# A change to a kernel

A Trainium2 kernel in Tile for eight cores. Each change is traced through the code before it is run; then its result is given, and at the end why.

## The inputs

The reference program's inputs, by name, type and shape, before any split over the cores:

~~~text
L0_attn_x: bfloat16 [4, 1024, 128]
L0_attn_ln_g: bfloat16 [128]
L0_attn_ln_b: bfloat16 [128]
L0_attn_Wq: bfloat16 [128, 128]
L0_attn_bq: bfloat16 [128]
L0_attn_Wk: bfloat16 [128, 128]
L0_attn_bk: bfloat16 [128]
L0_attn_Wv: bfloat16 [128, 128]
L0_attn_bv: bfloat16 [128]
L0_ffn_g_shared: bfloat16 [128]
L0_ffn_W1_s: bfloat16 [2, 128, 512]
L0_ffn_b1_s: bfloat16 [2, 512]
L0_ffn_W2_s: bfloat16 [2, 512, 128]
L0_ffn_b2_s: bfloat16 [2, 128]
L0_ffn_g_routed: bfloat16 [128]
L0_ffn_W1_r: bfloat16 [8, 128, 512]
L0_ffn_b1_r: bfloat16 [8, 512]
L0_ffn_W2_r: bfloat16 [8, 512, 128]
L0_ffn_b2_r: bfloat16 [8, 128]
L0_ffn_centroids: bfloat16 [128, 8]
~~~

## The kernel

This version passes the check below.

~~~python
import concourse.bass as bass
from concourse import mybir
from concourse.masks import make_identity
F32 = mybir.dt.float32
FR = mybir.dt.float32r
BF16 = mybir.dt.bfloat16
I32 = mybir.dt.int32
U32 = mybir.dt.uint32
ALU = mybir.AluOpType
AF = mybir.ActivationFunctionType
AX = mybir.AxisListType
G = 4
SCALE = 1.0 / (8.0 ** 0.5)
L_LO, L_HI = 2.0 ** -60, 2.0 ** 100
EPS = 1e-5
RMS_EPS = 1.1920928955078125e-07
E_CONST = 2.718281828459045
def input_shard_spec():
    return {"L0_attn_x": (("core_a", "core_b"), None, None)}
def flat(ap):
    return ap.rearrange("p a b -> p (a b)")
def kernel(tc, ins, outs):
    nc = tc.nc
    with (
        tc.sbuf_pool(name="const", bufs=1) as cp,
        tc.sbuf_pool(name="work", bufs=1) as wp,
        tc.psum_pool(name="ps", bufs=1) as pp,
    ):
        with tc.manual_schedule():
            _body(tc, nc, ins, outs[0], cp, wp, pp)
def _body(tc, nc, ins, out, cp, wp, pp):
    x = ins["L0_attn_x"][0]
    pid = nc.partition_id()
    half = pid & 1
    DV, PO, AC, PE = nc.vector, nc.gpsimd, nc.scalar, nc.tensor
    x_sb = cp.tile([128, 8, 128], BF16, name="x_sb")
    xo_sb = cp.tile([128, 4, 128], BF16, name="xo_sb")
    wq_raw = cp.tile([128, 128], BF16, name="wq_raw")
    wk_raw = cp.tile([128, 128], BF16, name="wk_raw")
    wv = cp.tile([128, 128], BF16, name="wv")
    brow_raw = cp.tile([1, 2, 128], BF16, name="brow_raw")
    colb = cp.tile([128, 4], BF16, name="colb")
    g0b = cp.tile([128, 2], BF16, name="g0b")
    bv_bc = cp.tile([128, 128], BF16, name="bv_bc")
    w1 = cp.tile([128, 10, 512], BF16, name="w1")
    w1z = cp.tile([128, 10, 512], BF16, name="w1z")
    w1p = cp.tile([128, 10, 512], BF16, name="w1p")
    w2 = cp.tile([128, 10, 4, 128], BF16, name="w2")
    b2 = cp.tile([10, 128], BF16, name="b2")
    cent_b = cp.tile([128, 8], BF16, name="cent_b")
    xr = x.rearrange("(t p) d -> p t d", p=128)
    nc.sync.dma_start(out=x_sb[:, 0:4, :], in_=xr[:, 0:4, :])
    nc.scalar.dma_start(out=x_sb[:, 4:8, :], in_=xr[:, 4:8, :])
    AC.preload_act_table_set("natural_log_exp_and_others")
    sy = nc.sync.dma_start
    sy(out=wk_raw[:], in_=ins["L0_attn_Wk"][:, :])
    sy(out=wq_raw[:], in_=ins["L0_attn_Wq"][:, :])
    sy(out=colb[:, 0:1], in_=ins["L0_attn_ln_g"][:, None])
    sy(out=colb[:, 1:2], in_=ins["L0_attn_ln_b"][:, None])
    sy(out=brow_raw[:, 0, :], in_=ins["L0_attn_bq"][None, :])
    sy(out=brow_raw[:, 1, :], in_=ins["L0_attn_bk"][None, :])
    sy(out=wv[:], in_=ins["L0_attn_Wv"][:, :])
    sy(out=bv_bc[:], in_=ins["L0_attn_bv"][None, :].broadcast_to([128, 128]))
    sy(out=colb[:, 2:3], in_=ins["L0_ffn_g_shared"][:, None])
    sy(out=colb[:, 3:4], in_=ins["L0_ffn_g_routed"][:, None])
    sy(out=g0b[:, 0:1], in_=ins["L0_ffn_g_shared"][None, 0:1].broadcast_to([128, 1]))
    sy(out=g0b[:, 1:2], in_=ins["L0_ffn_g_routed"][None, 0:1].broadcast_to([128, 1]))
    for nm, lo, hi in (("s", 0, 2), ("r", 2, 10)):
        a = ins["L0_ffn_W1_" + nm]
        sy(out=w1[:, lo:hi, :], in_=a.rearrange("e c h -> c e h"))
        sy(out=w1z[:, lo:hi, :], in_=a.rearrange("e c h -> c e h")[0:1, :, :].broadcast_to([128, hi - lo, 512]))
    sy(
        out=xo_sb[:],
        in_=x[bass.ds(half * 512, 512), :].rearrange("(t p) d -> p t d", p=128),
    )
    sy(out=w2[:, 0:2, :, :], in_=ins["L0_ffn_W2_s"].rearrange("e (a p) c -> p e a c", p=128))
    sy(out=w2[:, 2:10, :, :], in_=ins["L0_ffn_W2_r"].rearrange("e (a p) c -> p e a c", p=128))
    sy(out=b2[0:8, :], in_=ins["L0_ffn_b2_r"][:, :])
    sy(out=b2[8:10, :], in_=ins["L0_ffn_b2_s"][:, :])
    sy(out=cent_b[:], in_=ins["L0_ffn_centroids"][:, :])
    idb = cp.tile([128, 128], BF16, name="idb")
    idf = cp.tile([128, 128], F32, name="idf")
    idr = cp.tile([128, 128], FR, name="idr")
    wqp = cp.tile([128, 16, 32], FR, name="wqp")
    wkp = cp.tile([128, 16, 32], FR, name="wkp")
    wvr = cp.tile([128, 128], FR, name="wvr")
    brow = cp.tile([1, 2, 16, 32], BF16, name="brow")
    ones = cp.tile([1, 2], BF16, name="ones")
    col = cp.tile([128, 4], F32, name="col")
    g0f = cp.tile([128, 2], F32, name="g0f")
    qkb = cp.tile([128, 2, 4], F32, name="qkb")
    vaug = cp.tile([128, 8, 16, 32], BF16, name="vaug")
    lall = cp.tile([128, 2, 4, 2, 4], F32, name="lall")
    iota8 = cp.tile([128, 2, 8], F32, name="iota8")
    iota8i = cp.tile([128, 2, 8], I32, name="iota8i")
    expc = cp.tile([128, 16], F32, name="expc")
    mhalf = cp.tile([128, 2], F32, name="mhalf")
    ones2 = cp.tile([128, 2], F32, name="ones2")
    qp = cp.tile([128, G, 512], FR, name="qp")
    kp = cp.tile([128, G, 1024], FR, name="kp")
    xnT = cp.tile([128, 1024], FR, name="xnT")
    y_tok = cp.tile([128, 4, 128], F32, name="y_tok")
    flag = cp.tile([1, 1], I32, name="flag")
    DV.memset(ones[:], 1.0)
    DV.memset(brow[:], 0.0)
    DV.memset(brow[:, 1, :, 8:9], 1.0)
    make_identity(nc, idb[:])
    PO.memset(wkp[:].bitcast(F32), 0.0)
    PO.memset(wqp[:].bitcast(F32), 0.0)
    make_identity(nc, idf[:])
    PO.memset(vaug[:, :, :, 9:32], 0.0)
    PO.memset(vaug[:, :, :, 8:9], 1.0)
    PO.memset(expc[:], E_CONST)
    PO.memset(ones2[:], 1.0)
    PO.memset(mhalf[:], -0.5)
    PO.iota(iota8i[:], pattern=[[0, 2], [1, 8]], base=0, channel_multiplier=0)
    PO.tensor_copy(iota8[:], iota8i[:])
    z = wp.tile([128, 8, 128], FR, name="z")
    st1 = wp.tile([128, 8, 6], F32, name="st1")
    mv1 = wp.tile([128, 8, 2], F32, name="mv1")
    r1 = wp.tile([128, 8], F32, name="r1")
    nmr = wp.tile([128, 8], F32, name="nmr")
    for hh in range(2):
        sl = slice(4 * hh, 4 * hh + 4)
        for t in range(4 * hh, 4 * hh + 4):
            DV.bn_stats(st1[:, t, :], x_sb[:, t, :])
        for t in range(4 * hh, 4 * hh + 4):
            DV.bn_aggr(mv1[:, t, :], st1[:, t, :])
        DV.tensor_scalar(r1[:, sl], mv1[:, sl, 1], 1.0 + EPS, EPS * EPS, ALU.mult, ALU.add)
        AC.activation(r1[:, sl], r1[:, sl], AF.Ln)
        AC.activation(r1[:, sl], r1[:, sl], AF.Exp, scale=-0.5)
        if hh == 0:
            DV.tensor_copy(idr[:], idb[:])
            DV.tensor_copy(wkp[:, :, 0:8], wk_raw[:].rearrange("p (h d) -> p h d", d=8))
            DV.scalar_tensor_tensor(nmr[:, 0:4], mv1[:, 0:4, 0], -1.0, r1[:, 0:4], ALU.mult, ALU.mult)
    for t in range(4):
        AC.activation(z[:, t, :], x_sb[:, t, :], AF.Identity, scale=r1[:, t : t + 1], bias=nmr[:, t : t + 1])
    DV.tensor_copy(wqp[:, :, 0:8], wq_raw[:].rearrange("p (h d) -> p h d", d=8))
    for t in range(4, 8):
        DV.tensor_scalar(z[:, t, :], x_sb[:, t, :], mv1[:, t, 0:1], r1[:, t : t + 1], ALU.subtract, ALU.mult)
    DV.tensor_copy(col[:, 0:2], colb[:, 0:2])
    for i in (1, 0):
        DV.tensor_copy(brow[:, i, :, 0:8], brow_raw[:, i, :].rearrange("p (h d) -> p h d", d=8))
    def stile():
        return pp.tile([128, 3, 512], F32, name="s", tag="s", bufs=2)
    def mtile(dt=F32):
        return pp.tile([128, 512 * 4 // mybir.dt.size(dt)], dt, name="m", tag="m", bufs=1)
    def ytile():
        return pp.tile([128, 512], F32, name="y", tag="y", bufs=1)
    tx = stile()
    for t in range(8):
        PE.matmul(tx[:, t // 4, (t % 4) * 128 : (t % 4) * 128 + 128], lhsT=z[:, t, :], rhs=idr[:], start=True, stop=True)
    AC.activation(xnT[:, 0:512], tx[:, 0, :], AF.Identity, scale=col[:, 0:1], bias=col[:, 1:2])
    DV.tensor_scalar(xnT[:, 512:1024], tx[:, 1, :], col[:, 0:1], col[:, 1:2], ALU.mult, ALU.add)
    bq = mtile()
    for i in range(2):
        for g in range(G):
            c = 2 * (4 * i + g)
            PE.matmul(bq[:, c : c + 2], lhsT=flat(brow[:, i, 4 * g : 4 * g + 4, :]), rhs=ones[:], start=True, stop=True)
    DV.tensor_copy(
        qkb[:].rearrange("p i g -> p (i g)"), bq[:, 0:16].rearrange("p (k two) -> p k two", two=2)[:, :, 0]
    )
    def project(ps, g, i, lo, n, eng):
        wpad = (wqp, wkp)[i]
        dst = (qp, kp)[i][:, g, lo : lo + n]
        rhs = xnT[:, bass.ds(half * 512 + lo, n)] if i == 0 else xnT[:, lo : lo + n]
        PE.matmul(ps, lhsT=flat(wpad[:, 4 * g : 4 * g + 4, :]), rhs=rhs, start=True, stop=True)
        b = qkb[:, i, g : g + 1]
        if eng is AC:
            AC.activation(dst, ps, AF.Identity, bias=b)
        else:
            DV.tensor_scalar(dst, ps, b, None, ALU.add)
    def values(k):
        vp = mtile()
        for u in range(4):
            t = 4 * k + u
            PE.matmul(vp[:, u * 128 : u * 128 + 128], lhsT=xnT[:, t * 128 : t * 128 + 128], rhs=wvr[:], start=True, stop=True)
        for u in range(0, 4, 2):
            t = 4 * k + u
            DV.tensor_tensor(
                vaug[:, t : t + 2, :, 0:8],
                vp[:, u * 128 : u * 128 + 256].rearrange("p (u h d) -> p u h d", u=2, d=8),
                bv_bc[:].rearrange("p (h d) -> p h d", d=8).unsqueeze(1).broadcast_to([128, 2, 16, 8]),
                ALU.add,
            )
    items = [(hf, g, k, j) for hf in range(2) for g in range(G) for k in range(4) for j in range(4)]
    steps = []
    for hf in range(2):
        own = items[64 * hf : 64 * hf + 64]
        steps += [own[i : i + 3] for i in range(0, 64, 3)]
    NA = len(steps) // 2
    NS = len(steps)
    ptile = {}
    yt = {}
    def scores(i):
        s = stile()
        n = len(steps[i])
        for u in range(2):
            for c, (hf, g, k, j) in enumerate(steps[i]):
                kt = 2 * k + u
                PE.matmul(
                    s[:, c, u * 256 : u * 256 + 256],
                    lhsT=kp[32 * j : 32 * j + 32, g, kt * 128 : kt * 128 + 128],
                    rhs=qp[32 * j : 32 * j + 32, g, hf * 256 : hf * 256 + 256],
                    start=True,
                    stop=True,
                    tile_position=(32 * j, 0),
                )
        p = wp.tile([128, 3, 512], BF16, name="p", tag="p", bufs=5)
        AC.activation(p[:, :n, :], s[:, :n, :], AF.Exp, scale=SCALE)
        for c, it in enumerate(steps[i]):
            ptile[it] = (i, p, c)
    def av(batch):
        for u in range(2):
            for it in batch:
                hf, g, k, j = it
                _, p, c = ptile[it]
                kt = 2 * k + u
                if kt == 0 and j == 0:
                    yt[hf, g] = ytile()
                PE.matmul(
                    yt[hf, g][32 * j : 32 * j + 32, 0:256],
                    lhsT=vaug[:, kt, 4 * g + j, :],
                    rhs=p[:, c, u * 256 : u * 256 + 256],
                    start=(kt == 0),
                    stop=(kt == 7),
                    tile_position=(0, 32 * j),
                )
    def finish_a(hf, g):
        yT = wp.tile([128, 256], F32, name="yT", tag="yT", bufs=2)
        DV.tensor_copy(yT[:], yt[hf, g][:, 0:256])
        yt[hf, g] = yT
    def finish_b(hf, g):
        yT = yt[hf, g]
        tp = mtile()
        for t in range(2):
            PE.transpose(tp[:, t * 128 : t * 128 + 128], yT[:, t * 128 : t * 128 + 128], idf[:])
        tv = tp[:, 0:256].rearrange("p (t j r) -> p t j r", t=2, r=32)
        lv = lall[:, hf, g, :, :]
        rc = wp.tile([128, 2, 4], F32, name="rc", tag="rc", bufs=2)
        DV.reciprocal(rc[:], tv[:, :, :, 8])
        dst = y_tok[:, 2 * hf : 2 * hf + 2, 32 * g : 32 * g + 32]
        DV.tensor_tensor(
            dst.rearrange("p t (j d) -> p t j d", d=8),
            tv[:, :, :, 0:8],
            rc[:].unsqueeze(3).broadcast_to([128, 2, 4, 8]),
            ALU.mult,
        )
        DV.tensor_copy(lv, tv[:, :, :, 8])
        DV.tensor_tensor(dst, dst, xo_sb[:, 2 * hf : 2 * hf + 2, 32 * g : 32 * g + 32], ALU.add)
    def verdict():
        lf = lall[:].rearrange("p a b c d -> p (a b c d)")
        m = wp.tile([128, 64], F32, name="gm")
        mn = wp.tile([128, 1], F32, name="gmn")
        DV.tensor_single_scalar(m[:], lf, L_LO, ALU.is_ge)
        DV.scalar_tensor_tensor(m[:], lf, L_HI, m[:], ALU.is_le, ALU.mult)
        DV.tensor_reduce(mn[:], m[:], AX.X, ALU.min)
        tot = mtile()
        PE.matmul(tot[0:1, 0:2], lhsT=mn[:], rhs=ones2[:], start=True, stop=True)
        DV.tensor_single_scalar(flag[:], tot[0:1, 0:1], 127.5, ALU.is_ge)
    g0w = [False]
    def fold(e):
        k = 0 if e < 2 else 1
        if not g0w[0]:
            g0w[0] = True
            DV.tensor_copy(col[:, 2:4], colb[:, 2:4])
            DV.tensor_copy(g0f[:], g0b[:])
        DV.tensor_scalar(w1z[:, e, :], w1z[:, e, :], g0f[:, k : k + 1], None, ALU.mult)
        DV.scalar_tensor_tensor(
            w1p[:, e, :], w1[:, e, :], col[:, 2 + k : 3 + k], w1z[:, e, :], ALU.mult, ALU.subtract
        )
        if e == 9:
            sy(out=w1p[0:1, 0:2, :], in_=ins["L0_ffn_b1_s"][None, :, :])
            sy(out=w1p[0:1, 2:10, :], in_=ins["L0_ffn_b1_r"][None, :, :])
    def row_max():
        mx = wp.tile([128, 4, 16], F32, name="mx")
        for t in range(4):
            for h in range(16):
                g, j = h // 4, h % 4
                s = stile()
                for c in range(2):
                    PE.matmul(
                        s[:, c, :],
                        lhsT=qp[32 * j : 32 * j + 32, g, t * 128 : t * 128 + 128],
                        rhs=kp[32 * j : 32 * j + 32, g, c * 512 : c * 512 + 512],
                        start=True, stop=True, tile_position=(32 * j, 0),
                    )
                DV.tensor_reduce(mx[:, t, h : h + 1], s[:, 0:2, :], AX.XY, ALU.max, negate=True)
        aug = wp.tile([128, 4, 16, 32], F32, name="aug")
        DV.memset(aug[:], 0.0)
        DV.tensor_copy(aug[:, :, :, 8], mx[:])
        for t in range(4):
            for g in range(G):
                a = mtile()
                PE.transpose(a[:, 0:128], flat(aug[:, t, 4 * g : 4 * g + 4, :]), idf[:])
                d = qp[:, g, t * 128 : t * 128 + 128]
                DV.tensor_tensor(d, d, a[:, 0:128], ALU.add)
    mv2 = wp.tile([128, 4, 2], F32, name="mv2")
    rr = wp.tile([128, 2, 2, 2], F32, name="rr")
    rrv = wp.tile([128, 2, 2, 2], F32, name="rrv")
    un = wp.tile([128, 4, 128], F32, name="un")
    uhT = wp.tile([128, 512], BF16, name="uhT")
    ulT = wp.tile([128, 512], BF16, name="ulT")
    u1T = wp.tile([128, 512], BF16, name="u1T")
    gt = wp.tile([128, 4, 8], F32, name="gt")
    gT = wp.tile([10, 512], BF16, name="gT")
    acc = wp.tile([128, 4, 128], F32, name="acc")
    ob = wp.tile([128, 4, 128], BF16, name="ob")
    hA = wp.tile([128, 10, 4, 256], BF16, name="hA")
    def ln2(hf):
        st = wp.tile([128, 2, 6], F32, name="st2", tag="st2", bufs=2)
        for t in range(2):
            DV.bn_stats(st[:, t, :], y_tok[:, 2 * hf + t, :])
        for t in range(2):
            DV.bn_aggr(mv2[:, 2 * hf + t, :], st[:, t, :])
        var = mv2[:, 2 * hf : 2 * hf + 2, 1]
        DV.tensor_scalar(rrv[:, hf, 1, :], var, 1.0 + RMS_EPS, RMS_EPS * EPS, ALU.mult, ALU.add)
        DV.tensor_scalar(rrv[:, hf, 0, :], var, EPS, None, ALU.add)
        PO.tensor_tensor(rr[:, hf, 1, :], rrv[:, hf, 1, :], mhalf[:], ALU.pow)
        for t in range(2):
            tt = 2 * hf + t
            DV.tensor_scalar(
                un[:, tt, :], y_tok[:, tt, :], mv2[:, tt, 0:1], rr[:, hf, 1, t : t + 1], ALU.subtract, ALU.mult
            )
        PO.tensor_tensor(rr[:, hf, 0, :], rrv[:, hf, 0, :], mhalf[:], ALU.pow)
    def u_transpose(hf):
        up = mtile()
        for t in range(2):
            PE.transpose(up[:, t * 128 : t * 128 + 128], un[:, 2 * hf + t, :], idf[:])
        hs = slice(256 * hf, 256 * hf + 256)
        DV.tensor_copy(uhT[:, hs], up[:, 0:256])
        DV.tensor_copy(u1T[:, hs], uhT[:, hs])
        DV.memset(u1T[0:1, hs], 1.0)
        DV.tensor_tensor(ulT[:, hs], up[:, 0:256], uhT[:, hs], ALU.subtract)
    def router(hf):
        lgt = mtile()
        lg = lgt[:, 0:16].rearrange("p (t e) -> p t e", e=8)
        for t in range(2):
            ts = slice((2 * hf + t) * 128, (2 * hf + t) * 128 + 128)
            PE.matmul(lg[:, t, :], lhsT=uhT[:, ts], rhs=cent_b[:], start=True, stop=False)
            PE.matmul(lg[:, t, :], lhsT=ulT[:, ts], rhs=cent_b[:], start=False, stop=True)
        def w(name, shape, dt=F32):
            return wp.tile(shape, dt, name=name, tag=name, bufs=2)
        r2i = w("r2i", [128, 2])
        DV.reciprocal(r2i[:], rr[:, hf, 1, :])
        DV.scalar_tensor_tensor(r2i[:], r2i[:], -1.0, rr[:, hf, 0, :], ALU.mult, ALU.mult)
        sc = w("sc", [128, 2, 8])
        DV.tensor_tensor(sc[:], lg, r2i[:].unsqueeze(2).broadcast_to([128, 2, 8]), ALU.mult)
        PO.tensor_tensor(sc[:], expc[:].rearrange("p (t e) -> p t e", e=8), sc[:], ALU.pow)
        DV.tensor_scalar(sc[:], sc[:], 1.0, None, ALU.add)
        DV.reciprocal(sc[:], sc[:])
        ssum = w("ssum", [128, 2])
        DV.tensor_reduce(ssum[:], sc[:], AX.X, ALU.add)
        DV.reciprocal(ssum[:], ssum[:])
        m8 = w("m8", [128, 2, 8])
        i8 = w("i8", [128, 2, 8], U32)
        for t in range(2):
            DV.max(m8[:, t, :], sc[:, t, :])
        for t in range(2):
            DV.max_index(i8[:, t, :], m8[:, t, :], sc[:, t, :])
        i2 = w("i2", [128, 2, 2])
        DV.tensor_copy(i2[:], i8[:, :, 0:2])
        ma = w("ma", [128, 2, 8])
        mb = w("mb", [128, 2, 8])
        DV.tensor_tensor(ma[:], iota8[:], i2[:, :, 0:1].broadcast_to([128, 2, 8]), ALU.is_equal)
        DV.tensor_tensor(mb[:], iota8[:], i2[:, :, 1:2].broadcast_to([128, 2, 8]), ALU.is_equal)
        DV.tensor_tensor(ma[:], ma[:], mb[:], ALU.add)
        gth = gt[:, 2 * hf : 2 * hf + 2, :]
        DV.tensor_tensor(sc[:], sc[:], ssum[:].unsqueeze(2).broadcast_to([128, 2, 8]), ALU.mult)
        DV.tensor_tensor(gth, sc[:], ma[:], ALU.mult)
        gb = w("gb", [128, 2, 10], BF16)
        DV.memset(gb[:], 1.0)
        DV.tensor_copy(gb[:, :, 0:8], gth)
        gp = mtile(BF16)
        for t in range(2):
            PE.transpose(gp[0:10, t * 128 : t * 128 + 128], gb[:, t, :], idb[:])
        DV.tensor_copy(gT[:, 256 * hf : 256 * hf + 256], gp[0:10, 0:256])
    def residual(hf):
        for t in range(2 * hf, 2 * hf + 2):
            DV.tensor_scalar(
                acc[:, t, :], y_tok[:, t, :], mv2[:, t, 0:1], rr[:, hf, 0, t - 2 * hf : t - 2 * hf + 1],
                ALU.subtract, ALU.mult,
            )
        tt = slice(2 * hf, 2 * hf + 2)
        DV.tensor_tensor(acc[:, tt, :], acc[:, tt, :], y_tok[:, tt, :], ALU.add)
    def up_a(e, a):
        hp = mtile()
        for u in range(2):
            PE.matmul(
                hp[:, u * 256 : u * 256 + 256], lhsT=w1p[:, e, (a + u) * 128 : (a + u) * 128 + 128], rhs=u1T[:, 0:256],
                start=True, stop=True,
            )
        DV.tensor_copy(hA[:, e, a : a + 2, :], hp[:].rearrange("p (u t) -> p u t", u=2))
    oflip = [0]
    def otile():
        oflip[0] ^= 1
        return mtile() if oflip[0] else ytile()
    def shared_mm(ov, h, t):
        for e in (0, 1):
            for a in range(4):
                PE.matmul(ov, lhsT=h(e, a), rhs=w2[:, e, a, :], start=(e == 0 and a == 0), stop=False)
        PE.matmul(ov, lhsT=gT[:, t * 128 : t * 128 + 128], rhs=b2[:], start=False, stop=True)
    def routed_mm(ov, h, e):
        for a in range(4):
            PE.matmul(ov, lhsT=h(e, a), rhs=w2[:, e, a, :], start=(a == 0), stop=(a == 3))
    def combine(ov, e, t):
        dst = ob if e == 9 else acc
        DV.scalar_tensor_tensor(dst[:, t, :], ov, gt[:, t, e - 2 : e - 1], acc[:, t, :], ALU.mult, ALU.add)
    pj = stile()
    project(pj[:, 0, :], 0, 1, 0, 512, DV)
    project(pj[:, 2, :], 0, 0, 0, 512, AC)
    project(pj[:, 1, :], 0, 1, 512, 512, DV)
    DV.tensor_copy(wvr[:], wv[:])
    EG = 7
    hTA = [cp.tile([128, 4, 256], BF16, name=f"hTA{e}") for e in range(10)]
    def front(first):
        tasks = {}
        def at(i, f):
            tasks.setdefault(i, []).append(f)
        if first:
            at(0, lambda: values(0))
            at(1, lambda: values(1))
            for n, (g, i, lo) in enumerate([(g, i, lo) for g in range(1, G) for i, lo in ((0, 0), (1, 0), (1, 512))]):
                at(2 + n + (n // 3), lambda g=g, i=i, lo=lo: project(mtile()[:], g, i, lo, 512, DV))
            for e in range(10):
                at(4 + e * 3 // 2, lambda e=e: fold(e))
        b0 = NA + 3
        at(b0, lambda: ln2(0))
        at(b0 + 1, lambda: u_transpose(0))
        ups = [(e, a) for e in range(EG) for a in (0, 2)]
        for n, (e, a) in enumerate(ups):
            at(b0 + 2 + n, lambda e=e, a=a: up_a(e, a))
        at(b0 + 3, lambda: router(0))
        at(b0 + 6, lambda: residual(0))
        queue = []
        fin = []
        def avs(i, most):
            done = 0
            batch = []
            while queue and ptile[queue[0]][0] <= i - 2 and done < most:
                it = queue.pop(0)
                batch.append(it)
                done += 1
                if it[2] == 3 and it[3] == 3:
                    av(batch)
                    finish_a(it[0], it[1])
                    fin.append(it[0:2])
                    return
            av(batch)
        for i in range(NS):
            scores(i)
            queue.extend(steps[i])
            pend = fin[:]
            fin.clear()
            avs(i, 5)
            for f in pend:
                finish_b(*f)
            for f in tasks.pop(i, ()):
                f()
        for i in sorted(tasks):
            for f in tasks[i]:
                f()
        while queue or fin:
            pend = fin[:]
            fin.clear()
            avs(NS + 8, 16)
            for f in pend:
                finish_b(*f)
        for e in range(4):
            AC.activation(hTA[e][:], hA[:, e, :, :], AF.Gelu)
        ln2(1)
        verdict()
        u_transpose(1)
    front(True)
    ok = nc.values_load(flag[0:1, 0:1], min_val=0, max_val=1)
    with tc.If(ok == 0, preferred_fallthrough_block=False):
        row_max()
        front(False)
    ev = [cp.tile([128, 8, n * 128], BF16, name=f"ev{k}") for k, n in enumerate((2, 1, 1))]
    with tc.collective(replica_groups=[list(range(8))], shared_outs=[v[:] for v in ev], sems=3) as cc:
        def send(k, tiles):
            src = ob[:, tiles[0] : tiles[-1] + 1, :].rearrange("p t c -> p (t c)")
            cc.remote_dma_broadcast_einops(ev[k][:], src, remote_sem=cc.sems[k], repeat="R p f -> S p R f")
        def down_a(e):
            o = otile()
            for t in range(2):
                ov = o[:, t * 128 : t * 128 + 128]
                def h(ee, a, t=t):
                    return hTA[ee][:, a, t * 128 : t * 128 + 128]
                if e == 1:
                    shared_mm(ov, h, t)
                else:
                    routed_mm(ov, h, e)
            if e == 1:
                DV.tensor_tensor(
                    acc[:, 0:2, :], acc[:, 0:2, :], o[:, 0:256].rearrange("p (t c) -> p t c", c=128), ALU.add
                )
            else:
                for t in range(2):
                    combine(o[:, t * 128 : t * 128 + 128], e, t)
        hpA = {}
        def up_direct(e):
            hpA[e] = stile()
            for a in range(4):
                PE.matmul(
                    hpA[e][:, a // 2, (a % 2) * 256 : (a % 2) * 256 + 256],
                    lhsT=w1p[:, e, a * 128 : a * 128 + 128], rhs=u1T[:, 0:256], start=True, stop=True,
                )
        groups = [(0, 1, 2), (3, 4, 5), (6, 7, 8), (9,)]
        jobs = [(t, es) for t in (2, 3) for es in groups]
        hpB, hB = {}, {}
        def up_b(n):
            t, es = jobs[n]
            hpB[n] = stile()
            for c, e in enumerate(es):
                for a in range(4):
                    PE.matmul(
                        hpB[n][:, c, a * 128 : a * 128 + 128],
                        lhsT=w1p[:, e, a * 128 : a * 128 + 128],
                        rhs=u1T[:, t * 128 : t * 128 + 128],
                        start=True, stop=True,
                    )
        def gelu_b(n):
            t, es = jobs[n]
            hs = wp.tile([128, 3, 512], BF16, name="hTB", tag="hTB", bufs=4)
            AC.activation(hs[:, 0 : len(es), :], hpB[n][:, 0 : len(es), :], AF.Gelu)
            for c, e in enumerate(es):
                hB[t, e] = hs[:, c, :]
        def down_b(n):
            t, es = jobs[n]
            o = otile()
            def h(e, a):
                return hB[t, e][:, a * 128 : a * 128 + 128]
            for c, e in enumerate(es):
                ov = o[:, c * 128 : c * 128 + 128]
                if e == 1:
                    shared_mm(ov, h, t)
                elif e > 1:
                    routed_mm(ov, h, e)
            for c, e in enumerate(es):
                ov = o[:, c * 128 : c * 128 + 128]
                if e == 1:
                    DV.tensor_tensor(acc[:, t, :], acc[:, t, :], ov, ALU.add)
                elif e > 1:
                    combine(ov, e, t)
        up_direct(7)
        up_direct(8)
        for e in range(4, EG):
            AC.activation(hTA[e][:], hA[:, e, :, :], AF.Gelu)
        for e in range(EG, 10):
            if e == 9:
                up_direct(9)
            AC.activation(hTA[e][:].rearrange("p a t -> p (a t)"), hpA[e][:, 0:2, :].rearrange("p b c -> p (b c)"), AF.Gelu)
            if e == 8:
                up_b(0)
            if e == 7:
                for k in (1, 2, 3):
                    down_a(k)
                router(1)
                residual(1)
                down_a(4)
                down_a(5)
                down_a(6)
            down_a(e)
        up_b(1)
        send(0, (0, 1))
        for n in range(len(jobs)):
            gelu_b(n)
            if n + 2 < len(jobs):
                up_b(n + 2)
            down_b(n)
            if n == 3:
                send(1, (2,))
        send(2, (3,))
        for k in range(3):
            cc.wait_inc(cc.sems[k], 16, acquire=[ev[k][:]])
    ov = out[:, :, :].flatten().rearrange("(r t p d) -> p r t d", t=4, p=128, d=128)
    for k, n, t in ((0, 0, 0), (0, 1, 1), (1, 0, 2), (2, 0, 3)):
        eng = (nc.sync, nc.scalar)[t % 2]
        eng.dma_start(out=ov[:, :, t, :], in_=ev[k][:, :, n * 128 : n * 128 + 128])
~~~

## The check

Each version is built for the chip and then run in the instruction-level simulator with its race detector on. The run must end, and the outputs must be finite and agree with the reference within bounds. A version can fail by a data race, a semaphore race, a deadlock, NaN or inf, wrong values, a read of memory that it has not written, or a refusal by the build. The simulator fills memory that was never written with NaN and refuses most reads of bytes that still belong to an earlier tile. Tile gives a tile its slot at its first write; tiles of one tag take their slots in the order in which the code first writes them, while other ready work may be reordered; a deadlock over slots is found when the kernel is built.

## Change 1, to the kernel above

~~~diff
--- before.py
+++ after.py
@@ -10,6 +10,8 @@
 AF = mybir.ActivationFunctionType
 AX = mybir.AxisListType
 G = 4
+WARM = 10
+FILL = 256
 SCALE = 1.0 / (8.0 ** 0.5)
 L_LO, L_HI = 2.0 ** -60, 2.0 ** 100
 EPS = 1e-5
@@ -101,6 +103,8 @@
     xnT = cp.tile([128, 1024], FR, name="xnT")
     y_tok = cp.tile([128, 4, 128], F32, name="y_tok")
     flag = cp.tile([1, 1], I32, name="flag")
+    warm = cp.tile([128, 512], BF16, name="warm")
+    DV.memset(warm[:], 0.0)
     DV.memset(ones[:], 1.0)
     DV.memset(brow[:], 0.0)
     DV.memset(brow[:, 1, :, 8:9], 1.0)
@@ -133,8 +137,10 @@
             DV.tensor_copy(idr[:], idb[:])
             DV.tensor_copy(wkp[:, :, 0:8], wk_raw[:].rearrange("p (h d) -> p h d", d=8))
             DV.scalar_tensor_tensor(nmr[:, 0:4], mv1[:, 0:4, 0], -1.0, r1[:, 0:4], ALU.mult, ALU.mult)
-    for t in range(4):
-        AC.activation(z[:, t, :], x_sb[:, t, :], AF.Identity, scale=r1[:, t : t + 1], bias=nmr[:, t : t + 1])
+            for t in range(4):
+                AC.activation(
+                    z[:, t, :], x_sb[:, t, :], AF.Identity, scale=r1[:, t : t + 1], bias=nmr[:, t : t + 1]
+                )
     DV.tensor_copy(wqp[:, :, 0:8], wq_raw[:].rearrange("p (h d) -> p h d", d=8))
     for t in range(4, 8):
         DV.tensor_scalar(z[:, t, :], x_sb[:, t, :], mv1[:, t, 0:1], r1[:, t : t + 1], ALU.subtract, ALU.mult)
@@ -147,16 +153,19 @@
         return pp.tile([128, 512 * 4 // mybir.dt.size(dt)], dt, name="m", tag="m", bufs=1)
     def ytile():
         return pp.tile([128, 512], F32, name="y", tag="y", bufs=1)
+    wps = stile()
+    for _ in range(WARM):
+        PE.matmul(wps[:, 0, :], lhsT=warm[:, 0:128], rhs=warm[:], start=True, stop=True)
     tx = stile()
     for t in range(8):
         PE.matmul(tx[:, t // 4, (t % 4) * 128 : (t % 4) * 128 + 128], lhsT=z[:, t, :], rhs=idr[:], start=True, stop=True)
-    AC.activation(xnT[:, 0:512], tx[:, 0, :], AF.Identity, scale=col[:, 0:1], bias=col[:, 1:2])
-    DV.tensor_scalar(xnT[:, 512:1024], tx[:, 1, :], col[:, 0:1], col[:, 1:2], ALU.mult, ALU.add)
     bq = mtile()
     for i in range(2):
         for g in range(G):
             c = 2 * (4 * i + g)
             PE.matmul(bq[:, c : c + 2], lhsT=flat(brow[:, i, 4 * g : 4 * g + 4, :]), rhs=ones[:], start=True, stop=True)
+    AC.activation(xnT[:, 0:512], tx[:, 0, :], AF.Identity, scale=col[:, 0:1], bias=col[:, 1:2])
+    DV.tensor_scalar(xnT[:, 512:1024], tx[:, 1, :], col[:, 0:1], col[:, 1:2], ALU.mult, ALU.add)
     DV.tensor_copy(
         qkb[:].rearrange("p i g -> p (i g)"), bq[:, 0:16].rearrange("p (k two) -> p k two", two=2)[:, :, 0]
     )
@@ -195,6 +204,8 @@
     def scores(i):
         s = stile()
         n = len(steps[i])
+        if FILL:
+            PE.matmul(s[:, 0, 0:FILL], lhsT=warm[:, 0:128], rhs=warm[:, 0:FILL], start=True, stop=True)
         for u in range(2):
             for c, (hf, g, k, j) in enumerate(steps[i]):
                 kt = 2 * k + u
@@ -248,13 +259,17 @@
         )
         DV.tensor_copy(lv, tv[:, :, :, 8])
         DV.tensor_tensor(dst, dst, xo_sb[:, 2 * hf : 2 * hf + 2, 32 * g : 32 * g + 32], ALU.add)
-    def verdict():
+    vd = {}
+    def verdict_a():
         lf = lall[:].rearrange("p a b c d -> p (a b c d)")
         m = wp.tile([128, 64], F32, name="gm")
         mn = wp.tile([128, 1], F32, name="gmn")
         DV.tensor_single_scalar(m[:], lf, L_LO, ALU.is_ge)
         DV.scalar_tensor_tensor(m[:], lf, L_HI, m[:], ALU.is_le, ALU.mult)
         DV.tensor_reduce(mn[:], m[:], AX.X, ALU.min)
+        vd[0] = mn
+    def verdict_b():
+        mn = vd[0]
         tot = mtile()
         PE.matmul(tot[0:1, 0:2], lhsT=mn[:], rhs=ones2[:], start=True, stop=True)
         DV.tensor_single_scalar(flag[:], tot[0:1, 0:1], 127.5, ALU.is_ge)
@@ -317,12 +332,13 @@
         DV.tensor_scalar(rrv[:, hf, 1, :], var, 1.0 + RMS_EPS, RMS_EPS * EPS, ALU.mult, ALU.add)
         DV.tensor_scalar(rrv[:, hf, 0, :], var, EPS, None, ALU.add)
         PO.tensor_tensor(rr[:, hf, 1, :], rrv[:, hf, 1, :], mhalf[:], ALU.pow)
+        PO.tensor_tensor(rr[:, hf, 0, :], rrv[:, hf, 0, :], mhalf[:], ALU.pow)
+    def ln2_b(hf):
         for t in range(2):
             tt = 2 * hf + t
             DV.tensor_scalar(
                 un[:, tt, :], y_tok[:, tt, :], mv2[:, tt, 0:1], rr[:, hf, 1, t : t + 1], ALU.subtract, ALU.mult
             )
-        PO.tensor_tensor(rr[:, hf, 0, :], rrv[:, hf, 0, :], mhalf[:], ALU.pow)
     def u_transpose(hf):
         up = mtile()
         for t in range(2):
@@ -332,7 +348,8 @@
         DV.tensor_copy(u1T[:, hs], uhT[:, hs])
         DV.memset(u1T[0:1, hs], 1.0)
         DV.tensor_tensor(ulT[:, hs], up[:, 0:256], uhT[:, hs], ALU.subtract)
-    def router(hf):
+    rt = {}
+    def router1(hf):
         lgt = mtile()
         lg = lgt[:, 0:16].rearrange("p (t e) -> p t e", e=8)
         for t in range(2):
@@ -347,6 +364,9 @@
         sc = w("sc", [128, 2, 8])
         DV.tensor_tensor(sc[:], lg, r2i[:].unsqueeze(2).broadcast_to([128, 2, 8]), ALU.mult)
         PO.tensor_tensor(sc[:], expc[:].rearrange("p (t e) -> p t e", e=8), sc[:], ALU.pow)
+        rt[hf] = (w, sc)
+    def router2(hf):
+        w, sc = rt[hf]
         DV.tensor_scalar(sc[:], sc[:], 1.0, None, ALU.add)
         DV.reciprocal(sc[:], sc[:])
         ssum = w("ssum", [128, 2])
@@ -371,18 +391,21 @@
         gb = w("gb", [128, 2, 10], BF16)
         DV.memset(gb[:], 1.0)
         DV.tensor_copy(gb[:, :, 0:8], gth)
+        rt[hf] = gb
+    def router3(hf):
+        gb = rt[hf]
         gp = mtile(BF16)
         for t in range(2):
             PE.transpose(gp[0:10, t * 128 : t * 128 + 128], gb[:, t, :], idb[:])
         DV.tensor_copy(gT[:, 256 * hf : 256 * hf + 256], gp[0:10, 0:256])
     def residual(hf):
         for t in range(2 * hf, 2 * hf + 2):
-            DV.tensor_scalar(
+            PO.tensor_scalar(
                 acc[:, t, :], y_tok[:, t, :], mv2[:, t, 0:1], rr[:, hf, 0, t - 2 * hf : t - 2 * hf + 1],
                 ALU.subtract, ALU.mult,
             )
         tt = slice(2 * hf, 2 * hf + 2)
-        DV.tensor_tensor(acc[:, tt, :], acc[:, tt, :], y_tok[:, tt, :], ALU.add)
+        PO.tensor_tensor(acc[:, tt, :], acc[:, tt, :], y_tok[:, tt, :], ALU.add)
     def up_a(e, a):
         hp = mtile()
         for u in range(2):
@@ -407,9 +430,9 @@
         dst = ob if e == 9 else acc
         DV.scalar_tensor_tensor(dst[:, t, :], ov, gt[:, t, e - 2 : e - 1], acc[:, t, :], ALU.mult, ALU.add)
     pj = stile()
-    project(pj[:, 0, :], 0, 1, 0, 512, DV)
-    project(pj[:, 2, :], 0, 0, 0, 512, AC)
-    project(pj[:, 1, :], 0, 1, 512, 512, DV)
+    project(pj[:, 0, 0:256], 0, 1, 0, 256, DV)
+    project(pj[:, 1, 0:256], 0, 0, 0, 256, AC)
+    project(pj[:, 2, 0:256], 0, 1, 256, 256, DV)
     DV.tensor_copy(wvr[:], wv[:])
     EG = 7
     hTA = [cp.tile([128, 4, 256], BF16, name=f"hTA{e}") for e in range(10)]
@@ -419,19 +442,23 @@
             tasks.setdefault(i, []).append(f)
         if first:
             at(0, lambda: values(0))
+            at(0, lambda: project(mtile()[:], 0, 1, 512, 512, DV))
             at(1, lambda: values(1))
+            at(3, lambda: project(mtile()[:, 0:256], 0, 0, 256, 256, DV))
             for n, (g, i, lo) in enumerate([(g, i, lo) for g in range(1, G) for i, lo in ((0, 0), (1, 0), (1, 512))]):
                 at(2 + n + (n // 3), lambda g=g, i=i, lo=lo: project(mtile()[:], g, i, lo, 512, DV))
             for e in range(10):
                 at(4 + e * 3 // 2, lambda e=e: fold(e))
         b0 = NA + 3
-        at(b0, lambda: ln2(0))
+        at(b0, lambda: (ln2(0), ln2_b(0)))
         at(b0 + 1, lambda: u_transpose(0))
         ups = [(e, a) for e in range(EG) for a in (0, 2)]
         for n, (e, a) in enumerate(ups):
             at(b0 + 2 + n, lambda e=e, a=a: up_a(e, a))
-        at(b0 + 3, lambda: router(0))
-        at(b0 + 6, lambda: residual(0))
+        at(b0 + 3, lambda: router1(0))
+        at(b0 + 4, lambda: residual(0))
+        at(b0 + 7, lambda: router2(0))
+        at(b0 + 10, lambda: router3(0))
         queue = []
         fin = []
         def avs(i, most):
@@ -466,11 +493,32 @@
             avs(NS + 8, 16)
             for f in pend:
                 finish_b(*f)
-        for e in range(4):
+        for e in range(5):
             AC.activation(hTA[e][:], hA[:, e, :, :], AF.Gelu)
         ln2(1)
-        verdict()
+        verdict_a()
+        down_a(1)
+        ln2_b(1)
         u_transpose(1)
+        verdict_b()
+        down_a(2)
+        router1(1)
+        down_a(3)
+    def down_a(e):
+        o = otile()
+        for t in range(2):
+            ov = o[:, t * 128 : t * 128 + 128]
+            def h(ee, a, t=t):
+                return hTA[ee][:, a, t * 128 : t * 128 + 128]
+            if e == 1:
+                shared_mm(ov, h, t)
+            else:
+                routed_mm(ov, h, e)
+        if e == 1:
+            DV.tensor_tensor(acc[:, 0:2, :], acc[:, 0:2, :], o[:, 0:256].rearrange("p (t c) -> p t c", c=128), ALU.add)
+        else:
+            for t in range(2):
+                combine(o[:, t * 128 : t * 128 + 128], e, t)
     front(True)
     ok = nc.values_load(flag[0:1, 0:1], min_val=0, max_val=1)
     with tc.If(ok == 0, preferred_fallthrough_block=False):
@@ -481,23 +529,6 @@
         def send(k, tiles):
             src = ob[:, tiles[0] : tiles[-1] + 1, :].rearrange("p t c -> p (t c)")
             cc.remote_dma_broadcast_einops(ev[k][:], src, remote_sem=cc.sems[k], repeat="R p f -> S p R f")
-        def down_a(e):
-            o = otile()
-            for t in range(2):
-                ov = o[:, t * 128 : t * 128 + 128]
-                def h(ee, a, t=t):
-                    return hTA[ee][:, a, t * 128 : t * 128 + 128]
-                if e == 1:
-                    shared_mm(ov, h, t)
-                else:
-                    routed_mm(ov, h, e)
-            if e == 1:
-                DV.tensor_tensor(
-                    acc[:, 0:2, :], acc[:, 0:2, :], o[:, 0:256].rearrange("p (t c) -> p t c", c=128), ALU.add
-                )
-            else:
-                for t in range(2):
-                    combine(o[:, t * 128 : t * 128 + 128], e, t)
         hpA = {}
         def up_direct(e):
             hpA[e] = stile()
@@ -545,22 +576,23 @@
                     combine(ov, e, t)
         up_direct(7)
         up_direct(8)
-        for e in range(4, EG):
+        for e in range(5, EG):
             AC.activation(hTA[e][:], hA[:, e, :, :], AF.Gelu)
+        down_a(4)
+        router2(1)
+        down_a(5)
+        residual(1)
         for e in range(EG, 10):
             if e == 9:
                 up_direct(9)
-            AC.activation(hTA[e][:].rearrange("p a t -> p (a t)"), hpA[e][:, 0:2, :].rearrange("p b c -> p (b c)"), AF.Gelu)
+            AC.activation(
+                hTA[e][:].rearrange("p a t -> p (a t)"), hpA[e][:, 0:2, :].rearrange("p b c -> p (b c)"), AF.Gelu
+            )
+            if e == 7:
+                down_a(6)
+                router3(1)
             if e == 8:
                 up_b(0)
-            if e == 7:
-                for k in (1, 2, 3):
-                    down_a(k)
-                router(1)
-                residual(1)
-                down_a(4)
-                down_a(5)
-                down_a(6)
             down_a(e)
         up_b(1)
         send(0, (0, 1))
~~~

### Trace

1. The diff in order.
   - `WARM`, `FILL` and a `warm` tile (1024 bytes per partition) with its DV memset.
   - The four `z` activations move inside `hh == 0`.
   - `wps = stile()` takes ten matmuls, and `bq` moves ahead of the `xnT` writes.
   - `scores` gets a fill matmul into `s[:, 0, 0:256]`.
   - `verdict` splits through `vd`, `ln2` gains `ln2_b`, and `router` splits in three through the dict `rt`.
   - `residual` moves to PO.
   - The first projections shrink to 256 columns, and two further projections become tasks at 0 and 3.
   - Tasks at `b0` onward move.
   - The tail of `front` gains a fifth Gelu, `down_a(1)` to `down_a(3)` and `router1(1)`.
   - `down_a` moves up.
   - After the `If`, `router2(1)`, `residual(1)`, `router3(1)` and `down_a(4)` to `down_a(6)` are reordered.

2. Warm-up. `DV.memset(warm[:], 0.0)` covers all 512 columns before any PE read. The output `wps[:, 0, :]` is 512 fp32, one bank. Tag `s` has two slots of three banks, and `m` and `y` one bank each, so 8 banks. `wps`, `tx` and `pj` follow one another: `pj` takes the slot that `wps` leaves after its last matmul. Nothing reads `wps`, so stale content there has no consumer.

3. `z` moved. `nmr[:, 0:4]` and `r1[:, 0:4]` are written within `hh == 0` before the activations. DV does not wait on AC for `z[:, 0:4]` before it starts the second half's statistics, so there is no cycle. `col` and `brow` are both filled before `tx` and `bq`, and `qkb` is still copied after the `bq` matmuls. This closes.

4. Fill matmul. Does it corrupt bank 0 of `s`? It has `start=True, stop=True` and multiplies zeros. For `c=0`, `u=0` then writes columns 0:256 with `start=True`, overwriting; `u=1` writes 256:512. The Trainium skill warns of different row tiles writing one bank together. The fill spans all four row groups, so it shares row group `j` with the next writer of bank 0, and matmuls in that group follow in program order. The other items write banks 1 and 2. AC reads only after all of them.

5. Projections by hand. `pj` writes k 0:256, q 0:256 and k 256:512 of group 0. Task 0 writes k 512:1024, and task 3 writes q 256:512. Step 0 reads `kt` 0 and 1, columns 0:256. Step 2 holds items 6, 7, 8; item 8 has k=2 and reads from column 512, after task 0. The half `hf=1` begins at step 22, long after task 3. Group 1 begins at step 5 (item 16), and its three projections sit at 2, 3, 4. `wvr` is copied before `front`. Every range has its writer first.

6. Timetable. Each half has 64 items, 22 steps, so NA=22, NS=44 and b0=25. `router1(0)` runs at 28, `residual(0)` at 29, `router2(0)` at 32, `router3(0)` at 35; the last `up_a` is at 40. `rt[0]` goes from `(w, sc)` to `gb` in that order. `residual` on PO reads SBUF only, which is legal since PO may not touch PSUM, and both `rr` halves are written earlier on PO.

7. Tail of `front`. `down_a(1)` needs `hTA[0]`, `hTA[1]` and `gT`, all produced. `otile` alternates m, y, m. Each m tile's DV consumers are written right after its PE producers, so the single slot is freed in order. Is repeated accumulation into `acc` a fault when `front(False)` runs? `residual(0)` overwrites `acc[:, 0:2]` again first, so the rerun starts clean. `mn` through `vd` is read within the same `front`. These close.

8. What crosses the conditional block? Code is traced as `front(True)`, then inside `tc.If(ok == 0)` `row_max(); front(False)`, then the tail. In the passing kernel `router(1)` ran entirely after the block, with fresh tiles, and what came across from `front` was tiles created once, such as `hTA`, `hA`, `acc`, `u1T`, `uhT`, `mv2`, `rr`. Now `router1(1)` is inside `front` and ends with `rt[hf] = (w, sc)`, where `sc = w("sc", [128, 2, 8])` makes a new tile at each call, `tag=name, bufs=2`.

9. Count the `sc` tiles. `front(True)` makes number 1 (half 0) and number 2 (half 1). Python always traces the body of the `If`, so `front(False)` makes numbers 3 and 4, and `rt[1]` is rebound to number 4. Afterwards `router2(1)` does `w, sc = rt[hf]` and `DV.tensor_scalar(sc[:], sc[:], 1.0, None, ALU.add)`: it reads number 4, whose only writers, `DV.tensor_tensor(sc[:], lg, ...)` and the PO pow, are inside the `If`.

10. Which path runs? `flag` is 1 when all 128 partitions' `mn` are 1, that is when every row sum lies between `L_LO` and `L_HI`. Ordinary inputs give this, so `ok == 0` is false and the block is skipped. Tile number 4 is then never written. Its bytes belong to number 2 if the two slots alternate, or to number 1 if the pool hands out slots otherwise. Alternation would leave number 2's numerically right scores at that address, but the tile read is still another one, and number 2 has no accessor left after the `If`. The stated check refuses a read of bytes that still belong to an earlier tile.

11. Other values kept across the block: `rt[1]` is the sole one. `gb` is made in `router2(1)` after the block, and `router3(1)` reads that one. `r2i` is used up in `router1`. `up_direct(7)` and `up_direct(8)` hold the two `s` slots; `up_b(0)` follows Gelu 7, and `up_direct(9)` follows Gelu 8. `gT` and `gt` for half 1 come before `down_b`.

12. Weighing. The only fault found is the read of `sc` number 4 after a skipped block; it is met on every schedule in which `ok` is 1. The remaining doubt is whether alternating slots let the old scores through unnoticed; if the slot differed and was let through, the gates would be wrong values. The forecast is a refused read of another tile's bytes in `router2(1)`.

Verdict before the run: it reads memory that it has not written, or goes out of bounds (chance of passing: 22 in 100).

### Result

The version read memory that it had not written, or went out of bounds.

~~~text
concourse.bass_interp.WorkerFailure: Worker process crashed during simulation: 1 (exit code 1), 2 (exit code 1), 3 (exit code 1), 4 (exit code 1), 5 (exit code 1), 6 (exit code 1), 7 (exit code 1), 8 (exit code 1)
Worker 1 raised RuntimeError: Attempt to read data for sbuf tensor sc_2631 (id: 223) accessed memory that's potentially conflicting with
- sc_1333 (line 360, id: 146)
(The other workers' errors are in this exception's `raised`, and on stderr.)
~~~

## Trying a fix

Steps 9 and 10 found this fault: `sc_2631` is likely the tile traced last, in the skipped `If`, and `sc_1333` likely an earlier occupant of its bytes. A repair can give `router2(1)` a tile that both passes write; one tile per half, made once, does so.

~~~diff
--- before.py
+++ after.py
@@ -350,4 +350,5 @@
         DV.tensor_tensor(ulT[:, hs], up[:, 0:256], uhT[:, hs], ALU.subtract)
     rt = {}
+    scs = [wp.tile([128, 2, 8], F32, name=f"sc{h}") for h in range(2)]
     def router1(hf):
         lgt = mtile()
@@ -362,5 +363,5 @@
         DV.reciprocal(r2i[:], rr[:, hf, 1, :])
         DV.scalar_tensor_tensor(r2i[:], r2i[:], -1.0, rr[:, hf, 0, :], ALU.mult, ALU.mult)
-        sc = w("sc", [128, 2, 8])
+        sc = scs[hf]
         DV.tensor_tensor(sc[:], lg, r2i[:].unsqueeze(2).broadcast_to([128, 2, 8]), ALU.mult)
         PO.tensor_tensor(sc[:], expc[:].rearrange("p (t e) -> p t e", e=8), sc[:], ALU.pow)
~~~

`scs[1]` is written by `router1(1)` before the `If` and rewritten inside it only when that body runs, so `router2(1)` reads valid scores on both paths, as `acc` and `hA` already do. Two single tiles replace two slots, so space is unchanged. The remaining risk is a second fault behind the crash, such as the fill matmul or the moved `down_a` calls; their orders count out, so a pass is likely. Chance of passing: 88 in 100.

The patched version passed the check.

The run confirms that the patched version passes; it was not run on a chip. The patch cures the fault: `scs[1]` is written before the `If`, and again inside it only when that body runs. `sc` keeps one tile per half, so no part of the change is given up. No second place needs mending, because `router2(1)` makes its other tiles after the block. That `front(False)` itself runs correctly is not shown.

## Why change 1 failed

A tile call makes a new tile whenever Python traces it, and tracing an `If` body rebinds a Python variable even when the chip skips that body. After the join the name means the tile traced last.

In the passing kernel `router(1)` ran wholly after the block, so its `sc` was written and read there.

On a chip the read returns whatever lies in the slot. If it is the half-1 scores of `front(True)`, the result is right by accident of slot order; otherwise the gates are wrong. The message prints no addresses (not run).

The trace in hindsight. The forecast was right. Steps 8 to 10 decided it.

Step 11 is false: "`rt[1]` is the sole one". `oflip[0]` also crosses the block, and `otile` reads it after the join. Each `front` flips it three times (`down_a(1)` to `down_a(3)`), so after both it is back at 0. Step 7's "`otile` alternates m, y, m" therefore holds for `front(True)` alone; `front(False)` gets y, m, y. The flip selects a tag only and harms nothing.

Step 12's open doubt, whether the old scores get through unnoticed, is settled for this run: the read was refused.

To carry over. When work is split so that one part is traced both before and inside a conditional block and the rest after it, check that any tile handed over through a Python variable, and read after the block before it is written there, is the same tile on both paths, not a fresh one whose only writer stands in the skipped block.
